# Conditioned RMS norm, multi-head attention, output projection and residual add

A Trainium2 kernel in raw Bass, and a series of changes to it. Each change is traced through the code, then its result is given.

For each of 8 batches the kernel runs 8 head pairs and then three output-column passes, while the QKV product of the next pair, or of the next batch's first pair, is interleaved with the current pair's attention. Every compute engine walks the same step list (`STEPS`, or `STEPS_LAST` for the last pair) and executes its own part of each step. TensorE does products and transposes into eight PSUM banks, ScalarE the high parts, squares and exponentials, VectorE most drains, the maxima, most sums and about half of the low parts, GpSimd the other low parts and the powers, and the sync queue all DMAs. FP32 operands are split into F32R high and low parts so that several matmuls rebuild the product. Only semaphores with running counts order the engines; some start with credits so that the first pass through a buffer does not wait.

## The inputs

The reference program's inputs, by name, type and shape:

~~~text
x: float32 [8, 512, 1024]
cond_2048: float32 [8, 1024]
L0_cond_W_emb: float32 [1024, 2048]
L0_cond_b_emb: float32 [2048]
L0_cond_g_norm: float32 [1024]
L0_cond_W_qkv: float32 [1024, 3072]
L0_cond_g_q: float32 [64]
L0_cond_g_k: float32 [64]
L0_cond_W_out: float32 [1024, 1024]
~~~

## The kernel

This version passes the check below.

~~~python
from contextlib import ExitStack
import concourse.bass as bass
from concourse import mybir
F32 = mybir.dt.float32
F32R = mybir.dt.float32r
BF16 = mybir.dt.bfloat16
ALU = mybir.AluOpType
ACT = mybir.ActivationFunctionType
AX = mybir.AxisListType
P = 128
B, T, D = 8, 512, 1024
H, DH = 16, 64
PAIRS = H // 2
KT = D // P
TT = T // P
QKV = 3 * P
EPS = 1e-6
OUT_COLS = [(0, 384), (384, 384), (768, 256)]
NOUT = len(OUT_COLS)
JOBS = PAIRS + NOUT
FLIP_X = 2 * TT
FLIP_PAIR = 2 + 2 * TT
FLIP_BATCH = FLIP_X + PAIRS * FLIP_PAIR
CREDIT = 2
STEPS = """T0 T1 V C0 C1 C2 C3 D0 C4 M0 S0 C5 S1 N0 C6 S2 N1 C7 D1 S3 N2 C8 M1 N3 F0 S4 C9 F1 W0 S5 N4 C10
F2 W1 S6 N5 C11 D2 F3 W2 S7 N6 M2 C12 W3 N7 O0 L0 F4 C13 F5 W4 L1 C14 F6 W5 L2 C15 F7 W6 D3 L3 W7 M3 O1 Q""".split()
STEPS_LAST = """B A0 T0 T1 A1 V S0 X0 S1 N0 A2 X1 S2 N1 A3 S3 N2 X2 N3 C0 C1 X3 C2 C3 D0 F0 S4 C4 F1 W0 M0 S5 N4
C5 C6 F2 W1 S6 N5 C7 D1 F3 W2 S7 N6 C8 M1 C9 W3 C10 C11 D2 N7 O0 F4 C12 L0 M2 F5 W4 C13 L1 F6 W5 C14 L2 C15 D3 F7 W6 L3 M3 W7 O1 Q""".split()
def cond_attention(nc, x, cond_t, w_emb, b_emb, g_norm, w_qkv, g_q, g_k, w_out, out):
    x_rows = x.rearrange("b (t p) d -> b t p d", p=P)
    out_rows = out.rearrange("b (t p) d -> b t p d", p=P)
    w_pair = w_qkv.rearrange("a (k p) n -> a p k n", p=P)
    with ExitStack() as ctx:
        def sb(name, shape, dt=F32):
            return ctx.enter_context(nc.sbuf_tensor(name, shape, dt))
        def sem(name):
            return ctx.enter_context(nc.semaphore(name))
        def bank(name):
            return ctx.enter_context(nc.psum_tensor(name, [P, 512], F32))
        proj_bank = [bank(f"proj_bank{i}") for i in range(2)]
        score_bank = [bank(f"score_bank{i}") for i in range(2)]
        flip_bank = [bank(f"flip_bank{i}") for i in range(2)]
        pv_bank = [bank(f"pv_bank{i}") for i in range(2)]
        w_raw = sb("w_raw", [P, KT, QKV])
        w_split = sb("w_split", [P, KT, 2, QKV], F32R)
        wo_raw = sb("wo_raw", [P, KT, D])
        xn_hi = sb("xn_hi", [P, KT, T], F32R)
        xn_lo = sb("xn_lo", [P, KT, T], F32R)
        o_hi = sb("o_hi", [P, PAIRS, T], F32R)
        o_lo = sb("o_lo", [P, PAIRS, T], F32R)
        qk_stage = sb("qk_stage", [P, TT, 2 * P])
        v_stage = sb("v_stage", [P, TT, P])
        q_split = [sb(f"q_split{h}", [P, T], F32R) for h in range(2)]
        k_hi = [sb(f"k_hi{h}", [P, T], F32R) for h in range(2)]
        k_lo = [sb(f"k_lo{h}", [P, T], F32R) for h in range(2)]
        v_split = sb("v_split", [P, TT, 2 * P], F32R)
        probs = [sb(f"probs{h}", [P, TT, T]) for h in range(2)]
        pt_hi = [sb(f"pt_hi{i}", [P, T], F32R) for i in range(2)]
        pt_lo = [sb(f"pt_lo{i}", [P, T], F32R) for i in range(2)]
        x_tile = [sb(f"x_tile{i}", [P, D]) for i in range(2)]
        y_half = [sb(f"y_half{i}", [P, 512]) for i in range(2)]
        square_out = sb("square_out", [P, D], BF16)
        sq = [sb(f"sq{i}", [P, 2 * P]) for i in range(2)]
        o_part = sb("o_part", [P, T])
        o_pair = sb("o_pair", [P, T])
        NRES = 3
        res = [sb(f"res{i}", [P, 384]) for i in range(NRES)]
        ident = sb("ident", [P, P])
        neg_half = sb("neg_half", [P, 4])
        cond_sb = sb("cond_sb", [P, KT, B])
        b_col = sb("b_col", [P, 2 * KT])
        g_col = sb("g_col", [P, KT])
        gq_raw = sb("gq_raw", [P, 1])
        gq_col = sb("gq_col", [P, 1])
        gk_col = sb("gk_col", [P, 1])
        mod_t = sb("mod_t", [P, 2 * KT, B])
        mod = sb("mod", [P, B, 2 * KT])
        mod_now = sb("mod_now", [P, 2 * KT])
        x_ms = [sb(f"x_ms{i}", [P, 1]) for i in range(2)]
        x_ms_eps = [sb(f"x_ms_eps{i}", [P, 1]) for i in range(2)]
        x_rstd = [sb(f"x_rstd{i}", [P, 1]) for i in range(2)]
        qk_ms = sb("qk_ms", [P, TT, 4])
        qk_ms_eps = sb("qk_ms_eps", [P, TT, 4])
        qk_rstd = sb("qk_rstd", [P, TT, 4])
        neg_max = sb("neg_max", [P, 8])
        row_sum = sb("row_sum", [P, 8])
        row_inv = sb("row_inv", [P, 8])
        emb_tile = probs
        mod_rows = probs[0][0:B, :, :]
        const_loaded = sem("const_loaded")
        emb_loaded = [sem(f"emb_loaded{i}") for i in range(2)]
        emb_used = sem("emb_used")
        emb_done = sem("emb_done")
        ident_zero = sem("ident_zero")
        ident_ready = sem("ident_ready")
        mod_rows_ready = sem("mod_rows_ready")
        mod_turned = sem("mod_turned")
        mod_step = sem("mod_step")
        wo_loaded = sem("wo_loaded")
        wo_ready = sem("wo_ready")
        raw_loaded = [sem(f"raw_loaded{i}") for i in range(2)]
        w_hi_done = sem("w_hi_done")
        w_lo_even = sem("w_lo_even")
        w_lo_odd = sem("w_lo_odd")
        w_used = sem("w_used")
        x_loaded = [sem(f"x_loaded{i}") for i in range(2)]
        x_squared = sem("x_squared")
        x_ms_done = sem("x_ms_done")
        x_rstd_done = sem("x_rstd_done")
        x_scaled = sem("x_scaled")
        mod_now_done = sem("mod_now_done")
        xn_hi_done = sem("xn_hi_done")
        xn_lo_done = sem("xn_lo_done")
        proj_done = sem("proj_done")
        proj_drained = sem("proj_drained")
        v_staged = sem("v_staged")
        v_hi_done = sem("v_hi_done")
        v_lo_done = sem("v_lo_done")
        sq_done = sem("sq_done")
        qk_ms_done = sem("qk_ms_done")
        qk_eps_done = sem("qk_eps_done")
        qk_rstd_done = sem("qk_rstd_done")
        flip_full = sem("flip_full")
        flip_hi = sem("flip_hi")
        flip_free = sem("flip_free")
        score_full = sem("score_full")
        max_done = sem("max_done")
        exp_done = sem("exp_done")
        inv_done = sem("inv_done")
        probs_ready = sem("probs_ready")
        pv_used = sem("pv_used")
        o_part_done = sem("o_part_done")
        o_sum_done = sem("o_sum_done")
        o_hi_done = sem("o_hi_done")
        o_lo_done = sem("o_lo_done")
        res_loaded = [sem(f"res_loaded{i}") for i in range(NRES)]
        res_stored = [sem(f"res_stored{i}") for i in range(NRES)]
        def pair_no(b, p):
            return b * PAIRS + p
        def flip_no(b, p):
            return b * FLIP_BATCH + p * FLIP_PAIR + FLIP_X
        def job_no(b, p):
            return b * JOBS + p + 1
        def out_job(b, c):
            return b * JOBS + PAIRS + 1 + c
        def f32(ap):
            return ap.bitcast(F32)
        def rows(head):
            return slice(head * DH, head * DH + DH)
        def w_source(job_kind, kt):
            if job_kind == "qkv":
                return w_raw[:, kt, :], QKV
            c0, n = OUT_COLS[job_kind]
            return wo_raw[:, kt, c0:c0 + n], n
        def next_kind(kind):
            return kind + 1 if kind + 1 < NOUT else "qkv"
        def v_cols(hi):
            cols = v_split[:, :, :].rearrange("p t (a c) -> p t a c", c=DH)
            return cols[:, :, 0:4:3, :] if hi else cols[:, :, 1:3, :]
        block = ctx.enter_context(nc.Block())
        @block.tensor
        def _(pe):
            def product(j, tt, piece, n, act_hi, act_lo, wait_bank=True):
                dst = proj_bank[tt % 2][:, 0:n]
                if piece == 0 and wait_bank:
                    pe.wait_ge(proj_drained, j * TT + (tt - 1))
                for kt in (2 * piece, 2 * piece + 1):
                    if tt == 0:
                        pe.wait_ge(w_lo_odd if kt % 2 else w_lo_even, j * (KT // 2) + (kt // 2 + 1))
                    a_hi = act_hi[:, kt, tt * P:(tt + 1) * P]
                    a_lo = act_lo[:, kt, tt * P:(tt + 1) * P]
                    w_hi, w_lo = w_split[:, kt, 0, 0:n], w_split[:, kt, 1, 0:n]
                    nc.tensor.matmul(dst, a_hi, w_hi, start=(kt == 0), stop=False)
                    nc.tensor.matmul(dst, a_hi, w_lo, start=False, stop=False)
                    mm = nc.tensor.matmul(dst, a_lo, w_hi, start=False, stop=(kt == KT - 1))
                    if tt == TT - 1 and kt < KT - 1:
                        mm.then_inc(w_used, 1)
                    if kt == KT - 1:
                        mm.then_inc(proj_done, 1)
            def turn_x(u, n, r, wait_bank=True):
                for half in range(2):
                    if wait_bank or r > 0:
                        pe.wait_ge(flip_free, u + (2 * r + half - 1))
                    if half == 0:
                        pe.wait_ge(x_scaled, n + (r + 1))
                    for i in range(4):
                        kt = 4 * half + i
                        mm = nc.tensor.transpose(flip_bank[half][:, i * P:(i + 1) * P],
                                                 x_tile[r % 2][:, kt * P:(kt + 1) * P], ident[:, :])
                    mm.then_inc(flip_full, 1)
            def pair(b, p, steps, next_x):
                it, u0, j = pair_no(b, p), flip_no(b, p), job_no(b, p)
                up = u0 + 2 + (FLIP_X if next_x else 0)
                for step in steps:
                    kind, n = step[0], int(step[1:] or 0)
                    h, i = n // 4, n % 4
                    if kind == "T":
                        pe.wait_ge(flip_free, u0 + (n - 1))
                        if n == 0:
                            pe.wait_ge(proj_drained, j * TT)
                        for tt in range(TT):
                            mm = nc.tensor.transpose(flip_bank[n % 2][:, tt * P:(tt + 1) * P],
                                                     qk_stage[:, tt, n * P:(n + 1) * P], ident[:, :])
                        mm.then_inc(flip_full, 1)
                    elif kind == "X":
                        turn_x(u0 + 2, b * TT + TT, n)
                    elif kind == "C":
                        if next_x and i == 0:
                            pe.wait_ge(xn_lo_done, b * FLIP_X + (FLIP_X + 2 * h + 2))
                        product(j, h, i, QKV, xn_hi, xn_lo)
                    elif kind == "S":
                        pe.wait_ge(exp_done, it * 8 + (n - 2 + 1 + CREDIT))
                        if i == 0:
                            pe.wait_ge(flip_free, u0 + 2)
                        q_t = q_split[h][:, i * P:(i + 1) * P]
                        nc.tensor.matmul(score_bank[n % 2][:, :], q_t, k_hi[h][:, :], start=True, stop=False)
                        nc.tensor.matmul(score_bank[n % 2][:, :], q_t, k_lo[h][:, :], start=False,
                                         stop=True).then_inc(score_full, 1)
                    elif kind == "F":
                        pe.wait_ge(flip_free, up + (n - 1))
                        if i == 0:
                            pe.wait_ge(probs_ready, it * 8 + (4 * h + 4))
                        for qt in range(TT):
                            mm = nc.tensor.transpose(flip_bank[n % 2][:, qt * P:(qt + 1) * P],
                                                     probs[h][:, qt, i * P:(i + 1) * P], ident[:, :])
                        mm.then_inc(flip_full, 1)
                    elif kind == "W":
                        if i == 0:
                            pe.wait_ge(o_sum_done, it * 2 + (h - 1 + CREDIT))
                            pe.wait_ge(v_lo_done, it + 1)
                        pe.wait_ge(flip_free, up + (n + 1))
                        v_t = v_split[:, i, h * P:(h + 1) * P]
                        nc.tensor.matmul(pv_bank[h][:, :], v_t, pt_hi[n % 2][:, :], start=(i == 0), stop=False)
                        nc.tensor.matmul(pv_bank[h][:, :], v_t, pt_lo[n % 2][:, :], start=False,
                                         stop=(i == TT - 1)).then_inc(pv_used, 1)
            def project_out(b):
                pe.wait_ge(o_lo_done, b * PAIRS + (PAIRS + 1))
                for c, (_, n) in enumerate(OUT_COLS):
                    for tt in range(TT):
                        for piece in range(4):
                            product(out_job(b, c), tt, piece, n, o_hi, o_lo)
            pe.sem_inc(pv_used, CREDIT)
            pe.wait_ge(const_loaded, 16 * 5)
            emb_bank = [proj_bank[0], proj_bank[1], score_bank[0], score_bank[1]]
            for kt in range(KT):
                pe.wait_ge(emb_loaded[kt % 2], 16 * (kt // 2 + 1))
                for c in range(4):
                    mm = nc.tensor.matmul(emb_bank[c][0:B, :], cond_sb[:, kt, :], emb_tile[kt % 2][:, c, :],
                                          start=(kt == 0), stop=(kt == KT - 1))
                mm.then_inc(emb_used, 1)
            pe.wait_ge(ident_ready, 1)
            pe.wait_ge(mod_rows_ready, 1)
            for c in range(2 * KT):
                mm = nc.tensor.transpose(pv_bank[0][:, c * B:(c + 1) * B],
                                         mod_rows[:, c // 4, (c % 4) * P:(c % 4 + 1) * P], ident[0:B, 0:B])
            mm.then_inc(mod_turned, 1)
            for r in range(TT):
                turn_x(0, 0, r, wait_bank=False)
            for tt in range(TT):
                pe.wait_ge(xn_lo_done, 2 * tt + 2)
                for piece in range(4):
                    product(0, tt, piece, QKV, xn_hi, xn_lo, wait_bank=tt >= 2)
            with pe.Fori(0, B) as b:
                with pe.Fori(0, PAIRS - 1) as p:
                    pair(b, p, STEPS, False)
                pair(b, PAIRS - 1, STEPS_LAST, True)
                project_out(b)
        @block.scalar
        def _(act):
            def split_hi(j, kind, kt, wait_used=True):
                src, n = w_source(kind, kt)
                if wait_used:
                    if kt < KT - 1:
                        act.wait_ge(w_used, j * (KT - 1) + (kt + 1 - (KT - 1)))
                    else:
                        act.wait_ge(proj_done, j * TT)
                nc.scalar.copy(w_split[:, kt, 0, 0:n], src).then_inc(w_hi_done, 1)
            def square_x(n, r, first=False):
                act.wait_ge(x_loaded[r % 2], n * (2 * 16) + 16 * (r // 2 + 1))
                if not first or r > 0:
                    act.wait_ge(x_squared, n * TT + r)
                nc.scalar.activation(square_out[:, :], x_tile[r % 2][:, :], ACT.Square, scale=D ** -0.5,
                                     accum_out=x_ms[r % 2][:, :]).then_inc(x_squared, 1)
            def xn_high(n, u, r):
                for half in range(2):
                    act.wait_ge(flip_free, u + (2 * r + half + 1))
                    nc.scalar.copy(xn_hi[:, 4 * half:4 * half + 4, r * P:(r + 1) * P],
                                   y_half[half][:, :].rearrange("p (k t) -> p k t", k=4)).then_inc(xn_hi_done, 1)
            def stage_v_square_qk(q, j, tt):
                act.wait_ge(proj_done, j * TT + (tt + 1))
                nc.scalar.copy(v_stage[:, tt, :], proj_bank[tt % 2][:, 2 * P:3 * P]).then_inc(v_staged, 1)
                nc.scalar.activation(sq[tt % 2][:, :], proj_bank[tt % 2][:, 0:2 * P], ACT.Square,
                                     scale=DH ** -0.5).then_inc(sq_done, 1)
            def pair(b, p, steps, next_x):
                it, u0, j = pair_no(b, p), flip_no(b, p), job_no(b, p)
                up = u0 + 2 + (FLIP_X if next_x else 0)
                for step in steps:
                    kind, n = step[0], int(step[1:] or 0)
                    h, i = n // 4, n % 4
                    if kind == "V":
                        act.wait_ge(v_staged, it * TT + TT)
                        act.wait_ge(pv_used, it * 8 + CREDIT)
                        nc.scalar.copy(v_cols(True), v_stage[:, :, :].rearrange("p t (a c) -> p t a c", c=DH)
                                       ).then_inc(v_hi_done, 1)
                    elif kind == "T":
                        act.wait_ge(flip_full, u0 + (n + 1))
                        for head in range(2):
                            mine, other = rows(head), rows(1 - head)
                            if n == 0:
                                op = nc.scalar.activation(q_split[head][mine, :], flip_bank[0][mine, :], ACT.Copy,
                                                          scale=gq_col[mine, :])
                            else:
                                for to in (mine, other):
                                    op = nc.scalar.activation(k_hi[head][to, :], flip_bank[1][mine, :], ACT.Copy,
                                                              scale=gk_col[mine, :])
                        op.then_inc(flip_hi, 1)
                    elif kind == "A":
                        square_x(b + 1, n)
                    elif kind == "X":
                        if n == 0:
                            act.wait_ge(proj_done, j * TT)
                        xn_high(b + 1, u0 + 2, n)
                    elif kind == "S":
                        act.wait_ge(max_done, it * 8 + (n + 1))
                        if i == 0:
                            act.wait_ge(flip_full, u0 + (4 * h - 4))
                        nc.scalar.activation(probs[h][:, i, :], score_bank[n % 2][:, :], ACT.Exp,
                                             bias=neg_max[:, n:n + 1],
                                             accum_out=row_sum[:, n:n + 1]).then_inc(exp_done, 1)
                    elif kind == "F":
                        act.wait_ge(flip_full, up + (n + 1))
                        act.wait_ge(pv_used, it * 8 + (n - 1 + CREDIT))
                        nc.scalar.copy(pt_hi[n % 2][:, :], flip_bank[n % 2][:, :]).then_inc(flip_hi, 1)
                    elif kind == "O":
                        act.wait_ge(pv_used, it * 8 + (4 * n + 4 + CREDIT))
                        act.wait_ge(o_sum_done, it * 2 + (n - 1 + CREDIT))
                        mine, other = rows(n), rows(1 - n)
                        nc.scalar.copy(o_part[mine, :], pv_bank[n][other, :]).then_inc(o_part_done, 1)
                    elif kind == "Q":
                        act.wait_ge(o_sum_done, it * 2 + (2 + CREDIT))
                        nc.scalar.copy(o_hi[:, bass.ds(p, 1), :], o_pair[:, :].unsqueeze(1)).then_inc(o_hi_done, 1)
                    elif kind == "D":
                        if n == 0:
                            act.wait_ge(v_lo_done, it + 1)
                        act.wait_ge(qk_ms_done, it * TT + (TT + n - 1))
                        stage_v_square_qk(it + 1, j, n)
                    elif kind == "L":
                        if n % 2 == 0 and not next_x:
                            act.wait_ge(raw_loaded[n // 2], it * 16 + 16 * 3)
                        for kt in (2 * n, 2 * n + 1):
                            split_hi(j + 1, 0 if next_x else "qkv", kt)
            act.sem_inc(exp_done, CREDIT)
            for kt in range(KT):
                act.wait_ge(raw_loaded[kt // 4], 16)
                split_hi(0, "qkv", kt, wait_used=False)
            square_x(0, 0, first=True)
            square_x(0, 1, first=True)
            emb_bank = [proj_bank[0], proj_bank[1], score_bank[0], score_bank[1]]
            act.wait_ge(emb_used, KT)
            for c in range(4):
                cp = nc.scalar.copy(mod_rows[:, c, :], emb_bank[c][0:B, :])
            cp.then_inc(mod_rows_ready, 1)
            xn_high(0, 0, 0)
            square_x(0, 2, first=True)
            xn_high(0, 0, 1)
            square_x(0, 3, first=True)
            xn_high(0, 0, 2)
            xn_high(0, 0, 3)
            for tt in range(TT):
                if tt >= 2:
                    act.wait_ge(qk_ms_done, tt - 1)
                stage_v_square_qk(0, 0, tt)
            for kt in range(KT):
                act.wait_ge(raw_loaded[kt // 4], 32)
                split_hi(1, "qkv", kt)
            with act.Fori(0, B) as b:
                with act.Fori(0, PAIRS - 1) as p:
                    pair(b, p, STEPS, False)
                pair(b, PAIRS - 1, STEPS_LAST, True)
                for c in range(NOUT):
                    nxt = next_kind(c)
                    for kt in range(KT):
                        if nxt == "qkv" and kt % 4 == 0:
                            act.wait_ge(raw_loaded[kt // 4], b * (PAIRS * 16) + 16 * (PAIRS + 2))
                        split_hi(out_job(b, c) + 1, nxt, kt)
        @block.vector
        def _(dve):
            def split_lo(j, kind, kt):
                src, n = w_source(kind, kt)
                dve.wait_ge(w_hi_done, j * KT + (kt + 1))
                nc.vector.tensor_tensor(w_split[:, kt, 1, 0:n], src, f32(w_split[:, kt, 0, 0:n]),
                                        ALU.subtract).then_inc(w_lo_even, 1)
            def scale_x(n, r):
                dve.wait_ge(x_squared, n + (r + 1))
                nc.vector.tensor_scalar(x_ms_eps[r % 2][:, :], x_ms[r % 2][:, :], EPS, None,
                                        ALU.add).then_inc(x_ms_done, 1)
                dve.wait_ge(x_rstd_done, n + (r + 1))
                nc.vector.tensor_scalar(x_tile[r % 2][:, :], x_tile[r % 2][:, :], x_rstd[r % 2][:, :], None,
                                        ALU.mult).then_inc(x_scaled, 1)
            def modulate(n, u, r, first=False):
                for half in range(2):
                    dve.wait_ge(flip_full, u + (2 * r + half + 1))
                    if not first or r > 0:
                        dve.wait_ge(xn_lo_done, n * 2 + (2 * r + half - 1))
                    for i in range(4):
                        kt = 4 * half + i
                        op = nc.vector.tensor_scalar(y_half[half][:, i * P:(i + 1) * P],
                                                     flip_bank[half][:, i * P:(i + 1) * P],
                                                     mod_now[:, kt:kt + 1], mod_now[:, KT + kt:KT + kt + 1],
                                                     ALU.mult, ALU.add)
                    op.then_inc(flip_free, 1)
            def mean_squares(q, tt):
                dve.wait_ge(sq_done, q + (tt + 1))
                nc.vector.tensor_reduce(qk_ms[:, tt, :], sq[tt % 2][:, :].rearrange("p (h d) -> p h d", d=DH),
                                        AX.X, ALU.add).then_inc(qk_ms_done, 1)
                dve.wait_ge(qk_ms_done, q + (tt + 1))
                nc.vector.tensor_scalar(qk_ms_eps[:, tt, :], qk_ms[:, tt, :], EPS, None,
                                        ALU.add).then_inc(qk_eps_done, 1)
            def stage_qk(q, tt):
                dve.wait_ge(qk_rstd_done, q + (tt + 1))
                nc.vector.tensor_tensor(qk_stage[:, tt, :].rearrange("p (h d) -> p h d", d=DH),
                                        proj_bank[tt % 2][:, 0:2 * P].rearrange("p (h d) -> p h d", d=DH),
                                        qk_rstd[:, tt, :].unsqueeze(2).to_broadcast([P, 4, DH]),
                                        ALU.mult).then_inc(proj_drained, 1)
            def norm_probs(it, n):
                h, i = n // 4, n % 4
                dve.wait_ge(exp_done, it * 8 + (n + 1 + CREDIT))
                nc.vector.reciprocal(row_inv[:, n:n + 1], row_sum[:, n:n + 1]).then_inc(inv_done, 1)
                dve.wait_ge(inv_done, it * 8 + (n + 1))
                nc.vector.tensor_scalar(probs[h][:, i, :], probs[h][:, i, :], row_inv[:, n:n + 1], None,
                                        ALU.mult).then_inc(probs_ready, 1)
            def pair(b, p, steps, next_x):
                it, u0, j = pair_no(b, p), flip_no(b, p), job_no(b, p)
                up = u0 + 2 + (FLIP_X if next_x else 0)
                for step in steps:
                    kind, n = step[0], int(step[1:] or 0)
                    h, i = n // 4, n % 4
                    if kind == "T":
                        dve.wait_ge(flip_hi, it * FLIP_PAIR + (n + 1))
                        for head in range(2):
                            mine, other = rows(head), rows(1 - head)
                            if n == 0:
                                op = nc.vector.scalar_tensor_tensor(
                                    q_split[head][other, :], flip_bank[0][mine, :], gq_col[mine, :],
                                    f32(q_split[head][mine, :]), ALU.mult, ALU.subtract)
                            else:
                                for to in (mine, other):
                                    op = nc.vector.scalar_tensor_tensor(
                                        k_lo[head][to, :], flip_bank[1][mine, :], gk_col[mine, :],
                                        f32(k_hi[head][mine, :]), ALU.mult, ALU.subtract)
                        op.then_inc(flip_free, 1)
                    elif kind == "B":
                        nc.vector.tensor_copy(mod_now[:, :].unsqueeze(1), mod[:, bass.ds((b + 1) % B, 1), :]
                                              ).then_inc(mod_now_done, 1)
                    elif kind == "A":
                        scale_x(b * TT + TT, n)
                    elif kind == "X":
                        if n == 0:
                            dve.wait_ge(mod_now_done, b + 2)
                        modulate(b * TT + TT, u0 + 2, n)
                    elif kind == "S":
                        dve.wait_ge(score_full, it * 8 + (n + 1))
                        nc.vector.tensor_reduce(neg_max[:, n:n + 1], score_bank[n % 2][:, :], AX.X, ALU.max,
                                                negate=True).then_inc(max_done, 1)
                    elif kind == "N":
                        norm_probs(it, n)
                    elif kind == "F":
                        dve.wait_ge(flip_hi, it * FLIP_PAIR + (2 + n + 1))
                        nc.vector.tensor_tensor(pt_lo[n % 2][:, :], flip_bank[n % 2][:, :],
                                                f32(pt_hi[n % 2][:, :]), ALU.subtract).then_inc(flip_free, 1)
                    elif kind == "O":
                        dve.wait_ge(o_part_done, it * 2 + (n + 1))
                        if n == 0:
                            dve.wait_ge(o_lo_done, it + 1)
                        mine = rows(n)
                        nc.vector.tensor_tensor(o_pair[mine, :], pv_bank[n][mine, :], o_part[mine, :],
                                                ALU.add).then_inc(o_sum_done, 1)
                    elif kind == "D":
                        mean_squares(it * TT + TT, n)
                    elif kind == "M":
                        if n == 0:
                            dve.wait_ge(flip_full, u0 + 2)
                        stage_qk(it * TT + TT, n)
                    elif kind == "L":
                        split_lo(j + 1, 0 if next_x else "qkv", 2 * n)
            def add_residual(b, c, tt):
                g = c * TT + tt
                _, n = OUT_COLS[c]
                dve.wait_ge(proj_done, out_job(b, c) * TT + (tt + 1))
                dve.wait_ge(res_loaded[g % NRES], b * (16 * NOUT * TT // NRES) + 16 * (g // NRES + 1))
                nc.vector.tensor_tensor(res[g % NRES][:, 0:n], proj_bank[tt % 2][:, 0:n],
                                        res[g % NRES][:, 0:n], ALU.add).then_inc(proj_drained, 1)
            dve.sem_inc(o_sum_done, CREDIT)
            for kt in range(0, KT, 2):
                split_lo(0, "qkv", kt)
            scale_x(0, 0)
            scale_x(0, 1)
            dve.wait_ge(const_loaded, 16 * 5)
            nc.vector.tensor_scalar(gq_col[:, :], gq_raw[:, :], DH ** -0.5, None, ALU.mult).then_inc(mod_step, 1)
            dve.wait_ge(mod_turned, 1)
            nc.vector.tensor_tensor(mod_t[:, :, :], pv_bank[0][:, 0:2 * KT * B].rearrange("p (c b) -> p c b", b=B),
                                    b_col[:, :].unsqueeze(2).to_broadcast([P, 2 * KT, B]),
                                    ALU.add).then_inc(mod_step, 1)
            dve.wait_ge(mod_step, 2)
            nc.vector.tensor_scalar(mod_t[:, 0:KT, :], mod_t[:, 0:KT, :], 1.0, None, ALU.add).then_inc(mod_step, 1)
            dve.wait_ge(mod_step, 3)
            by_batch = mod[:, :, :].rearrange("p b c -> p c b")
            nc.vector.tensor_tensor(by_batch[:, 0:KT, :], mod_t[:, 0:KT, :],
                                    g_col[:, :].unsqueeze(2).to_broadcast([P, KT, B]),
                                    ALU.mult).then_inc(mod_step, 1)
            nc.vector.tensor_copy(by_batch[:, KT:2 * KT, :], mod_t[:, KT:2 * KT, :]).then_inc(mod_step, 1)
            dve.wait_ge(mod_step, 5)
            nc.vector.tensor_copy(mod_now[:, :], mod[:, 0, :]).then_inc(mod_now_done, 1)
            dve.wait_ge(mod_now_done, 1)
            modulate(0, 0, 0, first=True)
            scale_x(0, 2)
            modulate(0, 0, 1, first=True)
            scale_x(0, 3)
            modulate(0, 0, 2, first=True)
            modulate(0, 0, 3, first=True)
            dve.wait_ge(wo_loaded, 16)
            dve.wait_ge(ident_ready, 1)
            for kt in range(KT):
                d = wo_raw[:, kt, kt * P:(kt + 1) * P]
                op = nc.vector.tensor_tensor(d, d, ident[:, :], ALU.add)
            op.then_inc(wo_ready, 1)
            for tt in range(TT):
                mean_squares(0, tt)
                stage_qk(0, tt)
            for kt in range(0, KT, 2):
                split_lo(1, "qkv", kt)
            with dve.Fori(0, B) as b:
                with dve.Fori(0, PAIRS - 1) as p:
                    pair(b, p, STEPS, False)
                pair(b, PAIRS - 1, STEPS_LAST, True)
                for c in range(NOUT):
                    for tt in range(TT):
                        add_residual(b, c, tt)
                    for kt in range(0, KT, 2):
                        split_lo(out_job(b, c) + 1, next_kind(c), kt)
        @block.gpsimd
        def _(pool):
            def split_lo(j, kind, kt):
                src, n = w_source(kind, kt)
                pool.wait_ge(w_hi_done, j * KT + (kt + 1))
                nc.gpsimd.tensor_tensor(w_split[:, kt, 1, 0:n], src, f32(w_split[:, kt, 0, 0:n]),
                                        ALU.subtract).then_inc(w_lo_odd, 1)
            def rstd_x(n, r):
                pool.wait_ge(x_ms_done, n + (r + 1))
                nc.gpsimd.tensor_tensor(x_rstd[r % 2][:, :], x_ms_eps[r % 2][:, :], neg_half[:, 0:1],
                                        ALU.pow).then_inc(x_rstd_done, 1)
            def rstd_qk(q, tt):
                pool.wait_ge(qk_eps_done, q + (tt + 1))
                nc.gpsimd.tensor_tensor(qk_rstd[:, tt, :], qk_ms_eps[:, tt, :], neg_half[:, :],
                                        ALU.pow).then_inc(qk_rstd_done, 1)
            def xn_low(n, r):
                for half in range(2):
                    pool.wait_ge(xn_hi_done, n + (2 * r + half + 1))
                    cols = slice(4 * half, 4 * half + 4), slice(r * P, (r + 1) * P)
                    nc.gpsimd.tensor_tensor(xn_lo[:, cols[0], cols[1]],
                                            y_half[half][:, :].rearrange("p (k t) -> p k t", k=4),
                                            f32(xn_hi[:, cols[0], cols[1]]),
                                            ALU.subtract).then_inc(xn_lo_done, 1)
            def pair(b, p, steps, next_x):
                it, j = pair_no(b, p), job_no(b, p)
                for step in steps:
                    kind, n = step[0], int(step[1:] or 0)
                    if kind == "V":
                        pool.wait_ge(v_hi_done, it + 1)
                        nc.gpsimd.tensor_tensor(f32r_v_lo(0), v_stage[:, :, 0:DH],
                                                f32(v_split[:, :, 0:DH]), ALU.subtract)
                        nc.gpsimd.tensor_tensor(f32r_v_lo(1), v_stage[:, :, DH:P],
                                                f32(v_split[:, :, 3 * DH:4 * DH]),
                                                ALU.subtract).then_inc(v_lo_done, 1)
                    elif kind == "A":
                        rstd_x(b * TT + TT, n)
                    elif kind == "X":
                        xn_low(b * FLIP_X + FLIP_X, n)
                    elif kind == "Q":
                        pool.wait_ge(o_hi_done, it + 1)
                        nc.gpsimd.tensor_tensor(o_lo[:, bass.ds(p, 1), :], o_pair[:, :].unsqueeze(1),
                                                f32(o_hi[:, bass.ds(p, 1), :]),
                                                ALU.subtract).then_inc(o_lo_done, 1)
                    elif kind == "D":
                        rstd_qk(it * TT + TT, n)
                    elif kind == "L":
                        split_lo(j + 1, 0 if next_x else "qkv", 2 * n + 1)
            def f32r_v_lo(head):
                return v_split[:, :, (1 + head) * DH:(2 + head) * DH]
            pool.sem_inc(o_lo_done, 1)
            nc.gpsimd.memset(neg_half[:, :], -0.5)
            nc.gpsimd.memset(ident[:, :], 0.0).then_inc(ident_zero, 1)
            pool.wait_ge(ident_zero, 1)
            nc.gpsimd.affine_select(out=ident[:, :], in_=ident[:, :], compare_op=ALU.not_equal, fill=1.0, base=0,
                                    pattern=[[-1, P]], channel_multiplier=1).then_inc(ident_ready, 1)
            pool.wait_ge(ident_ready, 1)
            for kt in range(1, KT, 2):
                split_lo(0, "qkv", kt)
            rstd_x(0, 0)
            rstd_x(0, 1)
            xn_low(0, 0)
            rstd_x(0, 2)
            xn_low(0, 1)
            rstd_x(0, 3)
            xn_low(0, 2)
            xn_low(0, 3)
            for tt in range(TT):
                rstd_qk(0, tt)
            for kt in range(1, KT, 2):
                split_lo(1, "qkv", kt)
            with pool.Fori(0, B) as b:
                with pool.Fori(0, PAIRS - 1) as p:
                    pair(b, p, STEPS, False)
                pair(b, PAIRS - 1, STEPS_LAST, True)
                for c in range(NOUT):
                    for kt in range(1, KT, 2):
                        split_lo(out_job(b, c) + 1, next_kind(c), kt)
        def load_res(sp, b, g):
            c, tt = divmod(g, TT)
            c0, n = OUT_COLS[c]
            sp.wait_ge(res_stored[g % NRES], b * (16 * NOUT * TT // NRES) + 16 * (g // NRES + 1))
            sp.dma_start(res[g % NRES][:, 0:n].unsqueeze(1),
                         x_rows[bass.ds(b, 1), tt, :, c0:c0 + n].rearrange("a p d -> p a d")
                         ).then_inc(res_loaded[g % NRES], 16)
        @block.sync
        def _(sp):
            def load_pair(pair_index, after=None):
                for half in range(2):
                    if after is not None:
                        sp.wait_ge(w_lo_even, after * (KT // 2) + 2 * (half + 1))
                        sp.wait_ge(w_lo_odd, after * (KT // 2) + 2 * (half + 1))
                    kts = slice(4 * half, 4 * half + 4)
                    sp.dma_start(w_raw[:, kts, :].unsqueeze(1),
                                 w_pair[bass.ds(pair_index, 1), :, kts, :].rearrange("a p k n -> p a k n")
                                 ).then_inc(raw_loaded[half], 16)
            def load_x(nb, r):
                sp.dma_start(x_tile[r % 2][:, :].unsqueeze(1),
                             x_rows[bass.ds(nb, 1), r, :, :].rearrange("a p d -> p a d")
                             ).then_inc(x_loaded[r % 2], 16)
            nc_const = [
                (cond_sb[:, :, :], cond_t),
                (b_col[:, :], b_emb),
                (g_col[:, :], g_norm),
                (gq_raw[0:P, :], g_q.rearrange("(p a) -> p a", a=1)),
                (gk_col[0:P, :], g_k.rearrange("(p a) -> p a", a=1)),
            ]
            for i in range(NRES):
                sp.sem_inc(res_stored[i], 16)
            for dst, src in nc_const:
                sp.dma_start(dst, src).then_inc(const_loaded, 16)
            emb_rows = w_emb.rearrange("(k p) (c n) -> k p c n", p=P, n=512)
            for kt in range(KT):
                if kt >= 2:
                    sp.wait_ge(emb_used, kt - 1)
                sp.dma_start(emb_tile[kt % 2][:, :, :], emb_rows[kt]).then_inc(emb_loaded[kt % 2], 16)
                if kt == 0:
                    load_x(0, 0)
                if kt == 1:
                    load_x(0, 1)
                    load_pair(0)
            load_pair(1, after=0)
            for r in range(2, TT):
                sp.wait_ge(xn_lo_done, 2 * (r - 2) + 2)
                load_x(0, r)
            sp.dma_start(wo_raw[:, :, :], w_out.rearrange("(k p) n -> p k n", p=P)).then_inc(wo_loaded, 16)
            load_pair(2, after=1)
            with sp.Fori(0, B) as b:
                with sp.Fori(0, PAIRS - 1) as p:
                    load_pair((p + 3) % PAIRS, after=job_no(b, p) + 1)
                for r in range(TT):
                    sp.wait_ge(xn_lo_done, b * FLIP_X + (FLIP_X + 2 * (r - 2) + 2))
                    load_x((b + 1) % B, r)
                for c, (c0, n) in enumerate(OUT_COLS):
                    for tt in range(TT):
                        g = c * TT + tt
                        if g == 0:
                            for early in range(NRES - 1):
                                load_res(sp, b, early)
                        if g + NRES - 1 < NOUT * TT:
                            load_res(sp, b, g + NRES - 1)
                        sp.wait_ge(proj_drained, out_job(b, c) * TT + (tt + 1))
                        sp.dma_start(out_rows[bass.ds(b, 1), tt, :, c0:c0 + n].rearrange("a p d -> p a d"),
                                     res[g % NRES][:, 0:n].unsqueeze(1)).then_inc(res_stored[g % NRES], 16)
                load_pair(2, after=out_job(b, NOUT - 1) + 1)
            for i in range(NRES):
                sp.wait_ge(res_stored[i], B * 16 * NOUT * TT // NRES + 16)
            for half in range(2):
                sp.wait_ge(raw_loaded[half], 16 * (B * PAIRS + 3))
            for i in range(2):
                sp.wait_ge(x_loaded[i], 32 * (B + 1))
def kernel(x, cond_2048, L0_cond_W_emb, L0_cond_b_emb, L0_cond_g_norm, L0_cond_W_qkv, L0_cond_g_q, L0_cond_g_k,
           L0_cond_W_out):
    import numpy as np
    import concourse.bacc as bacc
    from concourse.bass_utils import run_bass_kernel_spmd
    w = np.asarray(L0_cond_W_qkv).reshape(D, 3, PAIRS, P).transpose(2, 0, 1, 3).reshape(PAIRS, D, QKV)
    data = {
        "x": np.ascontiguousarray(x),
        "cond_t": np.ascontiguousarray(np.asarray(cond_2048).T.reshape(KT, P, B).transpose(1, 0, 2)),
        "w_emb": np.ascontiguousarray(L0_cond_W_emb),
        "b_emb": np.ascontiguousarray(np.asarray(L0_cond_b_emb).reshape(2 * KT, P).T),
        "g_norm": np.ascontiguousarray(np.asarray(L0_cond_g_norm).reshape(KT, P).T),
        "w_qkv": np.ascontiguousarray(w),
        "g_q": np.concatenate([np.asarray(L0_cond_g_q)] * 2),
        "g_k": np.concatenate([np.asarray(L0_cond_g_k)] * 2),
        "w_out": np.ascontiguousarray(L0_cond_W_out),
    }
    nc = bacc.Bacc("TRN2", target_bir_lowering=False, num_devices=1)
    args = [nc.dram_tensor(f"in_{k}", a.shape, mybir.dt.from_np(a.dtype), kind="ExternalInput").ap()
            for k, a in data.items()]
    out = nc.dram_tensor("out_0", (B, T, D), F32, kind="ExternalOutput").ap()
    cond_attention(nc, *args, out)
    r = run_bass_kernel_spmd(nc, [{f"in_{k}": a for k, a in data.items()}], core_ids=[0])
    return r.results[0]["out_0"]
~~~

## The check

Each version is built for the chip and then run in the instruction-level simulator with its race detector on. The run must end, and the outputs must be finite and agree with the reference within bounds. A version can fail by a data race (a PSUM bank conflict among them), a semaphore race, a deadlock, NaN or inf, wrong values, a read of memory that it has not written, or a refusal by the build. The simulator fills memory that was never written with NaN and refuses most reads of bytes that still belong to an earlier tile.

## Change 1, to the kernel above

~~~diff
--- before.py
+++ after.py
@@ -587,7 +587,6 @@
                         split_lo(j + 1, 0 if next_x else "qkv", 2 * n + 1)
             def f32r_v_lo(head):
                 return v_split[:, :, (1 + head) * DH:(2 + head) * DH]
-            pool.sem_inc(o_lo_done, 1)
             nc.gpsimd.memset(neg_half[:, :], -0.5)
             nc.gpsimd.memset(ident[:, :], 0.0).then_inc(ident_zero, 1)
             pool.wait_ge(ident_zero, 1)
@@ -618,7 +617,7 @@
         def load_res(sp, b, g):
             c, tt = divmod(g, TT)
             c0, n = OUT_COLS[c]
-            sp.wait_ge(res_stored[g % NRES], b * (16 * NOUT * TT // NRES) + 16 * (g // NRES + 1))
+            sp.wait_ge(res_stored[g % NRES], b * (16 * NOUT * TT // NRES) + 16 * (g // NRES))
             sp.dma_start(res[g % NRES][:, 0:n].unsqueeze(1),
                          x_rows[bass.ds(b, 1), tt, :, c0:c0 + n].rearrange("a p d -> p a d")
                          ).then_inc(res_loaded[g % NRES], 16)
~~~

The change removes the initial increment of `o_lo_done` on GpSimd and lowers by 16 the `res_stored` count that `load_res` waits for. Two things are to be checked: whether every wait on `o_lo_done` asks for a count that earlier Q steps can supply, and whether `load_res` refills a `res` buffer only after the previous store from that buffer has landed.

VectorE's O0 keeps `dve.wait_ge(o_lo_done, it + 1)`, which asks for 1 in the first pair. `o_lo_done` now starts at 0, and its only remaining increment is in GpSimd's Q. That Q waits for `o_hi_done` from ScalarE's Q, which waits for `o_sum_done` >= 0 + 2 + CREDIT = 4. Two of the four are the credit; the other two come from O0 and O1 on VectorE. O0 therefore waits for itself through GpSimd and ScalarE.

The other engines stop behind it. W4 asks for `flip_free` >= 15, but eight x turns, T0, T1 and F0 to F3 give 14, and VectorE's F4 stands after O0. ScalarE stops at F6, which needs `flip_full` 17 while TensorE has supplied 16.

For `load_res`, the sync body's `sp.sem_inc(res_stored[i], 16)` remains, so the load for g = 3 asks for 16 and the credit alone meets it. It may be issued before the store of g = 0 has landed. That weaker wait belongs to the output stage, after all eight pairs, and the run deadlocks in the first.

Verdict: it deadlocks.

Result: the version deadlocked.

~~~text
DeadlockException: Deadlock detected!
simulate(): machine quiescent with 31 timeline(s) still parked — deadlock:
  core 0 I-1575: parked on SemWait { wait: SyncWait { sync_type: semaphore, id: 136, ant_name: Some("flip_full"), wait_mode: sem_ge_reg, wait_value: None, wait_reg: Some("Activation_tmp_1572") }, receive_overhead_ns: 4 }
  core 0 I-2275: parked on SemWait { wait: SyncWait { sync_type: semaphore, id: 148, ant_name: Some("o_lo_done"), wait_mode: sem_ge_reg, wait_value: None, wait_reg: Some("DVE_tmp_2272") }, receive_overhead_ns: 7 }
  core 0 I-2893: parked on SemWait { wait: SyncWait { sync_type: semaphore, id: 114, ant_name: Some("w_hi_done"), wait_mode: sem_ge_reg, wait_value: None, wait_reg: Some("Pool_tmp_2890") }, receive_overhead_ns: 35 }
[cut]
~~~

## Change 2, to the kernel above

~~~diff
--- before.py
+++ after.py
@@ -22,9 +22,9 @@
 FLIP_PAIR = 2 + 2 * TT
 FLIP_BATCH = FLIP_X + PAIRS * FLIP_PAIR
 CREDIT = 2
-STEPS = """T0 T1 V C0 C1 C2 C3 D0 C4 M0 S0 C5 S1 N0 C6 S2 N1 C7 D1 S3 N2 C8 M1 N3 F0 S4 C9 F1 W0 S5 N4 C10
-F2 W1 S6 N5 C11 D2 F3 W2 S7 N6 M2 C12 W3 N7 O0 L0 F4 C13 F5 W4 L1 C14 F6 W5 L2 C15 F7 W6 D3 L3 W7 M3 O1 Q""".split()
-STEPS_LAST = """B A0 T0 T1 A1 V S0 X0 S1 N0 A2 X1 S2 N1 A3 S3 N2 X2 N3 C0 C1 X3 C2 C3 D0 F0 S4 C4 F1 W0 M0 S5 N4
+STEPS = """V T0 T1 C0 C1 S0 C2 S1 N0 C3 D0 S2 N1 C4 S3 N2 M0 C5 N3 C6 F0 S4 C7 D1 F1 W0 S5 N4 C8 M1
+F2 W1 S6 N5 C9 F3 W2 S7 N6 C10 W3 C11 D2 N7 O0 C12 F4 L0 M2 C13 F5 W4 L1 C14 F6 W5 L2 C15 D3 F7 W6 L3 M3 W7 O1 Q""".split()
+STEPS_LAST = """B A0 A1 V T0 T1 S0 X0 S1 N0 A2 X1 S2 N1 A3 S3 N2 X2 N3 C0 C1 X3 C2 C3 D0 F0 S4 C4 F1 W0 M0 S5 N4
 C5 C6 F2 W1 S6 N5 C7 D1 F3 W2 S7 N6 C8 M1 C9 W3 C10 C11 D2 N7 O0 F4 C12 L0 M2 F5 W4 C13 L1 F6 W5 C14 L2 C15 D3 F7 W6 L3 M3 W7 O1 Q""".split()
 def cond_attention(nc, x, cond_t, w_emb, b_emb, g_norm, w_qkv, g_q, g_k, w_out, out):
     x_rows = x.rearrange("b (t p) d -> b t p d", p=P)
@@ -234,7 +234,7 @@
                         nc.tensor.matmul(pv_bank[h][:, :], v_t, pt_lo[n % 2][:, :], start=False,
                                          stop=(i == TT - 1)).then_inc(pv_used, 1)
             def project_out(b):
-                pe.wait_ge(o_lo_done, b * PAIRS + (PAIRS + 1))
+                pe.wait_ge(o_lo_done, b * PAIRS + PAIRS)
                 for c, (_, n) in enumerate(OUT_COLS):
                     for tt in range(TT):
                         for piece in range(4):
@@ -304,6 +304,8 @@
                                        ).then_inc(v_hi_done, 1)
                     elif kind == "T":
                         act.wait_ge(flip_full, u0 + (n + 1))
+                        if n == 0:
+                            act.wait_ge(score_full, it * 8)
                         for head in range(2):
                             mine, other = rows(head), rows(1 - head)
                             if n == 0:
@@ -471,7 +473,7 @@
                     elif kind == "O":
                         dve.wait_ge(o_part_done, it * 2 + (n + 1))
                         if n == 0:
-                            dve.wait_ge(o_lo_done, it + 1)
+                            dve.wait_ge(o_lo_done, it)
                         mine = rows(n)
                         nc.vector.tensor_tensor(o_pair[mine, :], pv_bank[n][mine, :], o_part[mine, :],
                                                 ALU.add).then_inc(o_sum_done, 1)
@@ -587,7 +589,6 @@
                         split_lo(j + 1, 0 if next_x else "qkv", 2 * n + 1)
             def f32r_v_lo(head):
                 return v_split[:, :, (1 + head) * DH:(2 + head) * DH]
-            pool.sem_inc(o_lo_done, 1)
             nc.gpsimd.memset(neg_half[:, :], -0.5)
             nc.gpsimd.memset(ident[:, :], 0.0).then_inc(ident_zero, 1)
             pool.wait_ge(ident_zero, 1)
@@ -618,21 +619,21 @@
         def load_res(sp, b, g):
             c, tt = divmod(g, TT)
             c0, n = OUT_COLS[c]
-            sp.wait_ge(res_stored[g % NRES], b * (16 * NOUT * TT // NRES) + 16 * (g // NRES + 1))
+            sp.wait_ge(res_stored[g % NRES], b * (16 * NOUT * TT // NRES) + 16 * (g // NRES))
             sp.dma_start(res[g % NRES][:, 0:n].unsqueeze(1),
                          x_rows[bass.ds(b, 1), tt, :, c0:c0 + n].rearrange("a p d -> p a d")
                          ).then_inc(res_loaded[g % NRES], 16)
         @block.sync
         def _(sp):
-            def load_pair(pair_index, after=None):
+            def load_pair(pair_index):
                 for half in range(2):
-                    if after is not None:
-                        sp.wait_ge(w_lo_even, after * (KT // 2) + 2 * (half + 1))
-                        sp.wait_ge(w_lo_odd, after * (KT // 2) + 2 * (half + 1))
                     kts = slice(4 * half, 4 * half + 4)
                     sp.dma_start(w_raw[:, kts, :].unsqueeze(1),
                                  w_pair[bass.ds(pair_index, 1), :, kts, :].rearrange("a p k n -> p a k n")
                                  ).then_inc(raw_loaded[half], 16)
+            def wait_split(j):
+                sp.wait_ge(w_lo_even, j * (KT // 2) + KT // 2)
+                sp.wait_ge(w_lo_odd, j * (KT // 2) + KT // 2)
             def load_x(nb, r):
                 sp.dma_start(x_tile[r % 2][:, :].unsqueeze(1),
                              x_rows[bass.ds(nb, 1), r, :, :].rearrange("a p d -> p a d")
@@ -644,8 +645,6 @@
                 (gq_raw[0:P, :], g_q.rearrange("(p a) -> p a", a=1)),
                 (gk_col[0:P, :], g_k.rearrange("(p a) -> p a", a=1)),
             ]
-            for i in range(NRES):
-                sp.sem_inc(res_stored[i], 16)
             for dst, src in nc_const:
                 sp.dma_start(dst, src).then_inc(const_loaded, 16)
             emb_rows = w_emb.rearrange("(k p) (c n) -> k p c n", p=P, n=512)
@@ -658,15 +657,18 @@
                 if kt == 1:
                     load_x(0, 1)
                     load_pair(0)
-            load_pair(1, after=0)
+            wait_split(0)
+            load_pair(1)
             for r in range(2, TT):
                 sp.wait_ge(xn_lo_done, 2 * (r - 2) + 2)
                 load_x(0, r)
             sp.dma_start(wo_raw[:, :, :], w_out.rearrange("(k p) n -> p k n", p=P)).then_inc(wo_loaded, 16)
-            load_pair(2, after=1)
+            wait_split(1)
+            load_pair(2)
             with sp.Fori(0, B) as b:
                 with sp.Fori(0, PAIRS - 1) as p:
-                    load_pair((p + 3) % PAIRS, after=job_no(b, p) + 1)
+                    wait_split(job_no(b, p) + 1)
+                    load_pair((p + 3) % PAIRS)
                 for r in range(TT):
                     sp.wait_ge(xn_lo_done, b * FLIP_X + (FLIP_X + 2 * (r - 2) + 2))
                     load_x((b + 1) % B, r)
@@ -681,9 +683,10 @@
                         sp.wait_ge(proj_drained, out_job(b, c) * TT + (tt + 1))
                         sp.dma_start(out_rows[bass.ds(b, 1), tt, :, c0:c0 + n].rearrange("a p d -> p a d"),
                                      res[g % NRES][:, 0:n].unsqueeze(1)).then_inc(res_stored[g % NRES], 16)
-                load_pair(2, after=out_job(b, NOUT - 1) + 1)
+                wait_split(out_job(b, NOUT - 1) + 1)
+                load_pair(2)
             for i in range(NRES):
-                sp.wait_ge(res_stored[i], B * 16 * NOUT * TT // NRES + 16)
+                sp.wait_ge(res_stored[i], B * 16 * NOUT * TT // NRES)
             for half in range(2):
                 sp.wait_ge(raw_loaded[half], 16 * (B * PAIRS + 3))
             for i in range(2):
~~~

The change reorders `STEPS` and `STEPS_LAST`, adds a `score_full` wait before T0, drops the initial credits of `o_lo_done` and `res_stored`, and moves `load_pair`'s waits into `wait_split`. Two things are to be checked: whether each wait on `o_lo_done` and `res_stored` matches a count starting at zero, and whether every reordered step finds its inputs complete and its destination free on each engine.

`o_lo_done` now rises only in GpSimd's Q, once per pair. O0 of pair `it` waits for `it`, so every earlier Q has read `o_pair`, and ScalarE's copy too, since Q waited for `o_hi_done`. `project_out` waits for `b * PAIRS + PAIRS`, every Q up to its batch's end. Use number 4b + g // 3 of a `res` buffer waits for that many stores of 16, and the closing 512 is 32 stores. All these waits match a start at zero.

In both lists M0 stands before C8 and M1 before C12, which ask `proj_drained` for j * TT + 1 and + 2. N3 precedes F0, N7 precedes F4, and C12 to C15 precede L0 to L3, so each weight slot is free when it is split again. V waits for the previous pair's W7 through `pv_used`, and D0 waits for `v_lo_done`. T0 waits for `score_full` at it * 8, every earlier score read of `q_split` and `k_hi`.

`wait_split` asks for four even and four odd low splits, and so for the high splits they waited for, all readers of `w_raw`, before either half is loaded. Each wait is met by work listed earlier.

Verdict: it passes the check.

Result: the version passed the check.

## Change 3, on top of change 2

~~~diff
--- before.py
+++ after.py
@@ -347,25 +347,23 @@
                         act.wait_ge(qk_ms_done, it * TT + (TT + n - 1))
                         stage_v_square_qk(it + 1, j, n)
                     elif kind == "L":
-                        if n % 2 == 0 and not next_x:
-                            act.wait_ge(raw_loaded[n // 2], it * 16 + 16 * 3)
                         for kt in (2 * n, 2 * n + 1):
                             split_hi(j + 1, 0 if next_x else "qkv", kt)
             act.sem_inc(exp_done, CREDIT)
             for kt in range(KT):
                 act.wait_ge(raw_loaded[kt // 4], 16)
                 split_hi(0, "qkv", kt, wait_used=False)
-            square_x(0, 0, first=True)
-            square_x(0, 1, first=True)
+            square_x(0, 0)
+            square_x(0, 1)
             emb_bank = [proj_bank[0], proj_bank[1], score_bank[0], score_bank[1]]
             act.wait_ge(emb_used, KT)
             for c in range(4):
                 cp = nc.scalar.copy(mod_rows[:, c, :], emb_bank[c][0:B, :])
             cp.then_inc(mod_rows_ready, 1)
             xn_high(0, 0, 0)
-            square_x(0, 2, first=True)
+            square_x(0, 2)
             xn_high(0, 0, 1)
-            square_x(0, 3, first=True)
+            square_x(0, 3)
             xn_high(0, 0, 2)
             xn_high(0, 0, 3)
             for tt in range(TT):
@@ -377,13 +375,16 @@
                 split_hi(1, "qkv", kt)
             with act.Fori(0, B) as b:
                 with act.Fori(0, PAIRS - 1) as p:
+                    for half in range(2):
+                        act.wait_ge(raw_loaded[half], pair_no(b, p) * 16 + 16 * 3)
                     pair(b, p, STEPS, False)
                 pair(b, PAIRS - 1, STEPS_LAST, True)
                 for c in range(NOUT):
                     nxt = next_kind(c)
+                    if nxt == "qkv":
+                        for half in range(2):
+                            act.wait_ge(raw_loaded[half], b * (PAIRS * 16) + 16 * (PAIRS + 2))
                     for kt in range(KT):
-                        if nxt == "qkv" and kt % 4 == 0:
-                            act.wait_ge(raw_loaded[kt // 4], b * (PAIRS * 16) + 16 * (PAIRS + 2))
                         split_hi(out_job(b, c) + 1, nxt, kt)
         @block.vector
         def _(dve):
@@ -616,13 +617,6 @@
                 for c in range(NOUT):
                     for kt in range(1, KT, 2):
                         split_lo(out_job(b, c) + 1, next_kind(c), kt)
-        def load_res(sp, b, g):
-            c, tt = divmod(g, TT)
-            c0, n = OUT_COLS[c]
-            sp.wait_ge(res_stored[g % NRES], b * (16 * NOUT * TT // NRES) + 16 * (g // NRES))
-            sp.dma_start(res[g % NRES][:, 0:n].unsqueeze(1),
-                         x_rows[bass.ds(b, 1), tt, :, c0:c0 + n].rearrange("a p d -> p a d")
-                         ).then_inc(res_loaded[g % NRES], 16)
         @block.sync
         def _(sp):
             def load_pair(pair_index):
@@ -639,9 +633,9 @@
                              x_rows[bass.ds(nb, 1), r, :, :].rearrange("a p d -> p a d")
                              ).then_inc(x_loaded[r % 2], 16)
             nc_const = [
-                (cond_sb[:, :, :], cond_t),
-                (b_col[:, :], b_emb),
-                (g_col[:, :], g_norm),
+                (cond_sb[:, :, :], cond_t.rearrange("(k p) b -> p k b", p=P)),
+                (b_col[:, :], b_emb.rearrange("(c p) -> p c", p=P)),
+                (g_col[:, :], g_norm.rearrange("(c p) -> p c", p=P)),
                 (gq_raw[0:P, :], g_q.rearrange("(p a) -> p a", a=1)),
                 (gk_col[0:P, :], g_k.rearrange("(p a) -> p a", a=1)),
             ]
@@ -691,6 +685,13 @@
                 sp.wait_ge(raw_loaded[half], 16 * (B * PAIRS + 3))
             for i in range(2):
                 sp.wait_ge(x_loaded[i], 32 * (B + 1))
+        def load_res(sp, b, g):
+            c, tt = divmod(g, TT)
+            c0, n = OUT_COLS[c]
+            sp.wait_ge(res_stored[g % NRES], b * (16 * NOUT * TT // NRES) + 16 * (g // NRES))
+            sp.dma_start(res[g % NRES][:, 0:n].unsqueeze(1),
+                         x_rows[bass.ds(b, 1), tt, :, c0:c0 + n].rearrange("a p d -> p a d")
+                         ).then_inc(res_loaded[g % NRES], 16)
 def kernel(x, cond_2048, L0_cond_W_emb, L0_cond_b_emb, L0_cond_g_norm, L0_cond_W_qkv, L0_cond_g_q, L0_cond_g_k,
            L0_cond_W_out):
     import numpy as np
@@ -699,10 +700,10 @@
     w = np.asarray(L0_cond_W_qkv).reshape(D, 3, PAIRS, P).transpose(2, 0, 1, 3).reshape(PAIRS, D, QKV)
     data = {
         "x": np.ascontiguousarray(x),
-        "cond_t": np.ascontiguousarray(np.asarray(cond_2048).T.reshape(KT, P, B).transpose(1, 0, 2)),
+        "cond_t": np.ascontiguousarray(np.asarray(cond_2048).T),
         "w_emb": np.ascontiguousarray(L0_cond_W_emb),
-        "b_emb": np.ascontiguousarray(np.asarray(L0_cond_b_emb).reshape(2 * KT, P).T),
-        "g_norm": np.ascontiguousarray(np.asarray(L0_cond_g_norm).reshape(KT, P).T),
+        "b_emb": np.ascontiguousarray(L0_cond_b_emb),
+        "g_norm": np.ascontiguousarray(L0_cond_g_norm),
         "w_qkv": np.ascontiguousarray(w),
         "g_q": np.concatenate([np.asarray(L0_cond_g_q)] * 2),
         "g_k": np.concatenate([np.asarray(L0_cond_g_k)] * 2),
~~~

The change hoists the `raw_loaded` waits, drops `first=True`, loads `cond_t`, `b_emb` and `g_norm` through rearranged DRAM views, and moves `load_res` below the sync body. Two things are to be checked: whether the rearranged loads are accepted and fill `cond_sb`, `b_col` and `g_col` in the former layout, and whether `load_res` is bound by the time the sync body calls it.

`cond_t` is now [1024, 8], and `"(k p) b -> p k b"` leaves `b` innermost with step 1: runs of eight elements, in the layout that `cond_sb` had. `b_emb` is now a flat array of 2048. `b_emb.rearrange("(c p) -> p c", p=P)` has 128 rows of step 1 and, as its last dimension, 16 elements of step 128. The values would land in `b_col` correctly, but no two elements of a row are adjacent. The Trainium skill's DMA page states that such a last dimension lowers to one descriptor per element and should be rearranged. `sp.dma_start(dst, src)` carries no permission for it, so the build refuses the second entry of `nc_const`. `g_norm`, with eight elements of step 128, has the same fault one entry later.

`load_res` is now defined after the decorated sync body. If the decorator runs the body on the spot, the name is unbound at its first call, a further fault. That call stands inside the batch loop, after the constant loads, so the `b_emb` load is met first and nothing is built.

Verdict: the build refuses it.

Result: the version was refused by the build.

~~~text
ValueError: Your last dimension for in_b_emb ap.ap=[[1, 128], [128, 16]] isn't contiguous! This results in O(n) DMAs for 1 element each. Fix or silence with `dma_start(..., allow_slow_non_contiguous=True)` or `with nc.allow_non_contiguous_dma(reason=...)`, which add [1, 1] padding
  line 716, in kernel: cond_attention(nc, *args, out)
  line 620, in cond_attention: @block.sync
  line 643, in _: sp.dma_start(dst, src).then_inc(const_loaded, 16)
~~~

## Change 4, to the kernel above

~~~diff
--- before.py
+++ after.py
@@ -471,7 +471,7 @@
                     elif kind == "O":
                         dve.wait_ge(o_part_done, it * 2 + (n + 1))
                         if n == 0:
-                            dve.wait_ge(o_lo_done, it + 1)
+                            dve.wait_ge(o_lo_done, it)
                         mine = rows(n)
                         nc.vector.tensor_tensor(o_pair[mine, :], pv_bank[n][mine, :], o_part[mine, :],
                                                 ALU.add).then_inc(o_sum_done, 1)
@@ -587,7 +587,6 @@
                         split_lo(j + 1, 0 if next_x else "qkv", 2 * n + 1)
             def f32r_v_lo(head):
                 return v_split[:, :, (1 + head) * DH:(2 + head) * DH]
-            pool.sem_inc(o_lo_done, 1)
             nc.gpsimd.memset(neg_half[:, :], -0.5)
             nc.gpsimd.memset(ident[:, :], 0.0).then_inc(ident_zero, 1)
             pool.wait_ge(ident_zero, 1)
~~~

The change removes the initial increment of `o_lo_done` on GpSimd and lowers by one the `o_lo_done` count that VectorE's O0 step waits for. Two things are to be checked: whether O0 overwrites `o_pair` only after the previous pair's Q step has read it, and whether the count `project_out` waits for on `o_lo_done` is reached by the Q steps that precede it.

`o_lo_done` starts at 0 and gains one in each GpSimd Q. O0 of pair `it` waits for `it`, so the Qs of all earlier pairs are complete. Each Q reads `o_pair` itself and first waits for `o_hi_done`, after ScalarE's read. O0 therefore overwrites `o_pair` only after both readers, and the first pair has nothing to wait for.

`project_out` still has `pe.wait_ge(o_lo_done, b * PAIRS + (PAIRS + 1))`, which is 9 at b = 0. Eight pairs precede it, so the count is 8. The ninth Q belongs to batch 1, and GpSimd must first pass the output splits of batch 0.

There `split_lo` for job 10, kt = 1, asks for `w_hi_done` >= 82, while jobs 0 to 9 have given 80. ScalarE's `split_hi` for job 10, kt = 0, asks for `w_used` >= 10 * 7 - 6 = 64, while jobs 0 to 8 have given 63. The 64th increment comes from a matmul of job 9, inside `project_out`, behind the wait at which TensorE stands. TensorE waits for GpSimd, GpSimd for ScalarE, ScalarE for TensorE: a deadlock.

Verdict: it deadlocks.

Result: the version deadlocked.

~~~text
DeadlockException: Deadlock detected!
simulate(): machine quiescent with 7 timeline(s) still parked — deadlock:
  Core 0: PE waits for PL, PL waits for ACT, ACT waits for PE.
  The program has branches, so an instruction said to be still to come may never run.
  Core 0: PE is stuck at I-3390 (FusedRegOps, just before kernel.py:173): o_lo_done (Sem148) is 8 and must be >= 9. PL I-2899 (TensorTensor, kernel.py:581) adds 1 on each pass of its loop, and PL is stuck in that loop at I-3018; 1 more instruction would add to it.
  Core 0: PL is stuck at I-3018 (TensorTensor, kernel.py:546): w_hi_done (Sem114) is 80 and must be >= 82. ACT I-1549 (TensorCopy, kernel.py:277) adds 1 on each pass of its loop, and ACT is stuck in that loop at I-1888; 39 more instructions would add to it.
[cut]
~~~

## Change 5, on top of change 2

~~~diff
--- before.py
+++ after.py
@@ -347,8 +347,6 @@
                         act.wait_ge(qk_ms_done, it * TT + (TT + n - 1))
                         stage_v_square_qk(it + 1, j, n)
                     elif kind == "L":
-                        if n % 2 == 0 and not next_x:
-                            act.wait_ge(raw_loaded[n // 2], it * 16 + 16 * 3)
                         for kt in (2 * n, 2 * n + 1):
                             split_hi(j + 1, 0 if next_x else "qkv", kt)
             act.sem_inc(exp_done, CREDIT)
@@ -377,13 +375,16 @@
                 split_hi(1, "qkv", kt)
             with act.Fori(0, B) as b:
                 with act.Fori(0, PAIRS - 1) as p:
+                    for half in range(2):
+                        act.wait_ge(raw_loaded[half], pair_no(b, p) * 16 + 16 * 3)
                     pair(b, p, STEPS, False)
                 pair(b, PAIRS - 1, STEPS_LAST, True)
                 for c in range(NOUT):
                     nxt = next_kind(c)
+                    if nxt == "qkv":
+                        for half in range(2):
+                            act.wait_ge(raw_loaded[half], b * (PAIRS * 16) + 16 * (PAIRS + 2))
                     for kt in range(KT):
-                        if nxt == "qkv" and kt % 4 == 0:
-                            act.wait_ge(raw_loaded[kt // 4], b * (PAIRS * 16) + 16 * (PAIRS + 2))
                         split_hi(out_job(b, c) + 1, nxt, kt)
         @block.vector
         def _(dve):
~~~

The change moves ScalarE's `raw_loaded` waits from the individual weight splits to the start of each looped pair and of the last output-column pass, covering both halves at once. Two things are to be checked: whether the loads behind each hoisted count can complete without work that follows the wait, and whether every `split_hi` from `w_raw` still runs after its half has landed.

Each load adds 16 to its half's `raw_loaded`, so the wait at pair (b, p) asks for load 8b + p + 3. At b = p = 0 this is `load_pair(2)` before the loops, behind `wait_split(1)`, whose splits also precede the loops. For p >= 1 the sync queue issues it in iteration p - 1, after the splits made in L0 to L3 of pair p - 1. For p = 0 of a later batch it is the closing `load_pair(2)` of batch b - 1, after that batch's stores and last splits. The last column pass asks for 128b + 160, load 8b + 10, issued in iteration p = 6. ScalarE has issued every high split these loads need before it waits, and the low splits and stores ahead of the loads need nothing that ScalarE issues after the wait. No circle arises.

L0 to L3 of a looped pair, and all eight splits in the last column pass, follow waits on both halves in ScalarE's own stream. L steps of `STEPS_LAST` read `wo_raw`. The next load into `w_raw` stays behind `wait_split`, so each split reads landed, current data.

Verdict: it passes the check.

Result: the version passed the check.

## Change 6, on top of change 5

~~~diff
--- before.py
+++ after.py
@@ -22,9 +22,9 @@
 FLIP_PAIR = 2 + 2 * TT
 FLIP_BATCH = FLIP_X + PAIRS * FLIP_PAIR
 CREDIT = 2
-STEPS = """V T0 T1 C0 C1 S0 C2 S1 N0 C3 D0 S2 N1 C4 S3 N2 M0 C5 N3 C6 F0 S4 C7 D1 F1 W0 S5 N4 C8 M1
-F2 W1 S6 N5 C9 F3 W2 S7 N6 C10 W3 C11 D2 N7 O0 C12 F4 L0 M2 C13 F5 W4 L1 C14 F6 W5 L2 C15 D3 F7 W6 L3 M3 W7 O1 Q""".split()
-STEPS_LAST = """B A0 A1 V T0 T1 S0 X0 S1 N0 A2 X1 S2 N1 A3 S3 N2 X2 N3 C0 C1 X3 C2 C3 D0 F0 S4 C4 F1 W0 M0 S5 N4
+STEPS = """T0 T1 V C0 C1 C2 C3 D0 C4 M0 S0 C5 S1 N0 C6 S2 N1 C7 D1 S3 N2 C8 M1 N3 F0 S4 C9 F1 W0 S5 N4 C10
+F2 W1 S6 N5 C11 D2 F3 W2 S7 N6 M2 C12 W3 N7 O0 L0 F4 C13 F5 W4 L1 C14 F6 W5 L2 C15 F7 W6 D3 L3 W7 M3 O1 Q""".split()
+STEPS_LAST = """B A0 T0 T1 A1 V S0 X0 S1 N0 A2 X1 S2 N1 A3 S3 N2 X2 N3 C0 C1 X3 C2 C3 D0 F0 S4 C4 F1 W0 M0 S5 N4
 C5 C6 F2 W1 S6 N5 C7 D1 F3 W2 S7 N6 C8 M1 C9 W3 C10 C11 D2 N7 O0 F4 C12 L0 M2 F5 W4 C13 L1 F6 W5 C14 L2 C15 D3 F7 W6 L3 M3 W7 O1 Q""".split()
 def cond_attention(nc, x, cond_t, w_emb, b_emb, g_norm, w_qkv, g_q, g_k, w_out, out):
     x_rows = x.rearrange("b (t p) d -> b t p d", p=P)
@@ -620,14 +620,17 @@
         def load_res(sp, b, g):
             c, tt = divmod(g, TT)
             c0, n = OUT_COLS[c]
-            sp.wait_ge(res_stored[g % NRES], b * (16 * NOUT * TT // NRES) + 16 * (g // NRES))
+            sp.wait_ge(res_stored[g % NRES], b * (16 * NOUT * TT // NRES) + 16 * (g // NRES + 1))
             sp.dma_start(res[g % NRES][:, 0:n].unsqueeze(1),
                          x_rows[bass.ds(b, 1), tt, :, c0:c0 + n].rearrange("a p d -> p a d")
                          ).then_inc(res_loaded[g % NRES], 16)
         @block.sync
         def _(sp):
-            def load_pair(pair_index):
+            def load_pair(pair_index, after=None):
                 for half in range(2):
+                    if after is not None:
+                        sp.wait_ge(w_lo_even, after * (KT // 2) + 2 * (half + 1))
+                        sp.wait_ge(w_lo_odd, after * (KT // 2) + 2 * (half + 1))
                     kts = slice(4 * half, 4 * half + 4)
                     sp.dma_start(w_raw[:, kts, :].unsqueeze(1),
                                  w_pair[bass.ds(pair_index, 1), :, kts, :].rearrange("a p k n -> p a k n")
@@ -646,6 +649,8 @@
                 (gq_raw[0:P, :], g_q.rearrange("(p a) -> p a", a=1)),
                 (gk_col[0:P, :], g_k.rearrange("(p a) -> p a", a=1)),
             ]
+            for i in range(NRES):
+                sp.sem_inc(res_stored[i], 16)
             for dst, src in nc_const:
                 sp.dma_start(dst, src).then_inc(const_loaded, 16)
             emb_rows = w_emb.rearrange("(k p) (c n) -> k p c n", p=P, n=512)
@@ -658,8 +663,7 @@
                 if kt == 1:
                     load_x(0, 1)
                     load_pair(0)
-            wait_split(0)
-            load_pair(1)
+            load_pair(1, after=0)
             for r in range(2, TT):
                 sp.wait_ge(xn_lo_done, 2 * (r - 2) + 2)
                 load_x(0, r)
~~~

The change restores the earlier step orders, the initial `res_stored` credit with its `load_res` count, and the `after` argument of `load_pair`, used for pair 1. Two things are to be checked: whether `load_pair(1, after=0)` overwrites each half of `w_raw` only after its readers finish, and whether every `res_stored` wait, the closing ones included, covers the intended stores given the credit.

`load_pair(1, after=0)` asks `w_lo_even` and `w_lo_odd` for 2 before half 0 and 4 before half 1. Two even and two odd splits are kt 0 to 3, exactly `w_raw[:, 0:4, :]`; four of each complete kt 4 to 7. Each low split waited for `w_hi_done`, so ScalarE's read is finished too, and no half is overwritten under a reader. The later loads keep `wait_split`. In the restored lists M0 precedes C8, M1 precedes C12, and C12 to C15 precede L0 to L3.

With the credit, load 4b + g // 3 of a `res` buffer waits for the credit plus that many stores; the last of these was issued at least one iteration earlier. The closing wait is 512, the credit plus 31 of 32 stores, so it leaves out each buffer's last store.

Those stores precede the final `load_pair(2)` on the same queue. Its 128 partitions use all 16 DMA engines, and the Trainium skill's DMA page states that a semaphore increment lands only after every earlier write from its engine. `raw_loaded` reaching 16 * 67 therefore covers them.

Verdict: it passes the check.

Result: the version passed the check.
